# A change to a kernel

A Trainium2 kernel in Tile. Each change is traced through the code before it is run; then its result is given, and at the end why.

## The inputs

From the reference program:

~~~python
kernel_name = 'mk_adaln_ffn_d2_seqx_r4_0cfc04'
~~~

The reference program's inputs, by name, type and shape:

~~~text
x: float32 [128, 64, 512]
cond_2048: float32 [128, 512]
L0_cond_W_ih: float32 [512, 1536]
L0_cond_W_hh: float32 [512, 1536]
L0_cond_b_ih: float32 [1536]
L0_cond_b_hh: float32 [1536]
L0_ffn_weight: float32 [512, 512]
L0_ffn_bias: float32 [512]
L1_cond_b: float32 [512]
L1_ffn_gate_w: float32 [64, 512]
L1_ffn_w_gate: float32 [64, 512, 352]
L1_ffn_w_up: float32 [64, 512, 352]
L1_ffn_w_down: float32 [64, 352, 512]
L1_ffn_sw_gate: float32 [512, 704]
L1_ffn_sw_up: float32 [512, 704]
L1_ffn_sw_down: float32 [704, 512]
~~~

## The kernel

This version passes the check below.

~~~python
from contextlib import ExitStack
import concourse.bass as bass
import concourse.tile as tile
from concourse import mybir
from concourse.masks import make_identity
from concourse._compat import with_exitstack
F32 = mybir.dt.float32
BF16 = mybir.dt.bfloat16
I32 = mybir.dt.int32
F32R = mybir.dt.float32r
AF = mybir.ActivationFunctionType
ALU = mybir.AluOpType
AX = mybir.AxisListType
PSUM = bass.MemoryType.PSUM
DRAM = bass.MemoryType.DRAM
P = 128
B = 128
T = 64
D = 512
KD = D // P
NE = 64
TOPK = 6
CAP = 64
EI = 352
SI = 704
NT = B * T
NPAD = 64
TW = D + NE
DS = 32
NSL = D // 2 // DS
EPS = 1e-10
def expert_chunks():
    return [(c * P, min(P, EI - c * P)) for c in range((EI + P - 1) // P)]
@with_exitstack
def adaln_ffn_kernel(
    ctx: ExitStack,
    tc: tile.TileContext,
    x: bass.AP,
    xT: bass.AP,
    cond: bass.AP,
    taps: bass.AP,
    w_ih: bass.AP,
    w_hh: bass.AP,
    b_ih: bass.AP,
    b_hh: bass.AP,
    wfT: bass.AP,
    fbias: bass.AP,
    cbias: bass.AP,
    gateT: bass.AP,
    w_gate: bass.AP,
    w_up: bass.AP,
    w_down: bass.AP,
    sw_gate: bass.AP,
    sw_up: bass.AP,
    sw_down: bass.AP,
    out: bass.AP,
):
    nc = tc.nc
    dram = ctx.enter_context(tc.tile_pool(name="dram", bufs=1, space=DRAM))
    x1c = dram.tile([2 * NSL, T, B, DS], F32, name="x1c")
    tab = dram.tile([NT + NPAD, TW], F32, name="tab")
    tzd = dram.tile([2 * NSL, T, DS, T], F32, name="tzd")
    const = ctx.enter_context(tc.tile_pool(name="const", bufs=1))
    ident = const.tile([P, P], F32, name="ident")
    make_identity(nc, ident)
    cum = const.tile([P, T, NE], BF16, name="cum")
    cb = const.tile([P, D], F32, name="cb")
    nc.sync.dma_start(out=cb, in_=cbias.partition_broadcast(P))
    def load_rows(dst, src):
        nc.sync.dma_start(out=dst, in_=src.rearrange("(k p) n -> p k n", p=P))
    conv = ExitStack()
    cv = conv.enter_context(tc.tile_pool(name="cv", bufs=1, side="right"))
    cvx = conv.enter_context(tc.tile_pool(name="cvx", bufs=2, side="right"))
    tzs = []
    for i in range(2):
        tz = cv.tile([P, 2, DS, T], F32, name=f"tz{i}")
        for hf in range(2):
            nc.gpsimd.memset(tz[hf * T : (hf + 1) * T, 1 - hf], 0.0)
        tzs.append(tz)
    tab_t = tab[0:NT, :].rearrange("(b t) w -> t b w", t=T)
    out_t = out[0:NT, :].rearrange("(b t) d -> t b d", t=T)
    def toeplitz(q):
        i = nc.sync.dma_start(
            out=tzd[q],
            in_=bass.AP(taps.tensor, taps.offset + q * DS * 2 * T, [[1, T], [2 * T, DS], [1, T]]),
        )
        tc.keep_in_program_order(i)
    def load_toeplitz(sl):
        for hf in range(2):
            nc.sync.dma_start(
                out=tzs[sl % 2][hf * T : (hf + 1) * T, hf], in_=tzd[hf * NSL + sl]
            )
    with (
        tc.tile_pool(name="w0", bufs=1) as w0,
        tc.tile_pool(name="io0", bufs=3) as io0,
        tc.tile_pool(name="gi", bufs=2) as gip,
        tc.tile_pool(name="el0", bufs=2) as el0,
        tc.tile_pool(name="ps_gh", bufs=1, space=PSUM) as ps_gh,
        tc.tile_pool(name="ps_gi", bufs=2, space=PSUM) as ps_gi,
        tc.tile_pool(name="ps_f", bufs=1, space=PSUM) as ps_f,
        tc.tile_pool(name="ps_t0", bufs=2, space=PSUM) as ps_t0,
    ):
        zrow = w0.tile([NPAD, TW], F32, name="zrow")
        nc.gpsimd.memset(zrow, 0.0)
        nc.sync.dma_start(out=tab[NT : NT + NPAD, :], in_=zrow)
        nc.sync.dma_start(out=out[NT : NT + NPAD, :], in_=zrow[:, :D])
        xts, xns = {}, {}
        def load_x(t):
            xt = io0.tile([P, KD, B], F32, name="xt")
            nc.gpsimd.dma_start(out=xt, in_=xT[t])
            xn = io0.tile([P, D], F32, name="xn")
            nc.gpsimd.dma_start(out=xn, in_=x[:, t, :])
            xts[t], xns[t] = xt, xn
        h = el0.tile([P, D], F32, name="h")
        nc.sync.dma_start(out=h, in_=cond)
        load_x(0)
        wih = w0.tile([P, KD, 3 * D], F32, name="wih")
        load_rows(wih, w_ih)
        whh = w0.tile([P, KD, 3 * D], F32, name="whh")
        load_rows(whh, w_hh)
        bi = w0.tile([P, 3 * D], F32, name="bi")
        nc.sync.dma_start(out=bi, in_=b_ih.partition_broadcast(P))
        bh = w0.tile([P, 3 * D], F32, name="bh")
        nc.sync.dma_start(out=bh, in_=b_hh.partition_broadcast(P))
        nc.vector.tensor_add(bi[:, : 2 * D], bi[:, : 2 * D], bh[:, : 2 * D])
        fb = w0.tile([P, D], F32, name="fb")
        nc.sync.dma_start(out=fb, in_=fbias.partition_broadcast(P))
        wf = cvx.tile([P, B, DS], F32, name="xc").rearrange("p b e -> p (b e)")
        wf = wf[:, : KD * D].rearrange("p (k o) -> p k o", k=KD)
        load_rows(wf, wfT)
        ones = w0.tile([P, P], F32, name="ones")
        nc.gpsimd.memset(ones, 1.0)
        wfl = wf.rearrange("p k o -> p (k o)")
        part = w0.tile([P, T], F32, name="part")
        nc.vector.tensor_reduce(
            part, wfl.rearrange("p (a c) -> p a c", a=T), AX.X, ALU.add, apply_absolute_value=True
        )
        total = w0.tile([P, 1], F32, name="total")
        nc.vector.tensor_reduce(total, part, AX.X, ALU.add)
        ps_s = ps_f.tile([P, D], F32, name="psf")
        nc.tensor.matmul(ps_s[:, 0:1], ones, total, start=True, stop=True)
        scale = w0.tile([P, 1], F32, name="scale")
        nc.vector.tensor_scalar(scale, ps_s[:, 0:1], 1.0 / (D * D), None, ALU.mult)
        half = w0.tile([P, 1], F32, name="half")
        nc.vector.tensor_scalar(half, scale, EPS, 0.5, ALU.add, ALU.mult)
        nhalf = w0.tile([P, 1], F32, name="nhalf")
        nc.vector.tensor_scalar(nhalf, half, -1.0, None, ALU.mult)
        sgn = w0.tile([P, KD, D], F32R, name="sgn")
        for k in range(KD):
            neg = el0.tile([P, D], F32, name="r")
            nc.vector.tensor_scalar(neg, wf[:, k, :], nhalf, None, ALU.is_lt)
            nc.vector.scalar_tensor_tensor(sgn[:, k, :], wf[:, k, :], half, neg, ALU.is_gt, ALU.subtract)
        def input_gates(t):
            xt = xts.pop(t)
            g = gip.tile([P, 3 * D], F32, name="gi")
            for c in range(3):
                cols = slice(c * D, (c + 1) * D)
                ps = ps_gi.tile([P, D], F32, name="psgi")
                for k in range(KD):
                    nc.tensor.matmul(
                        ps, xt[:, k, :], wih[:, k, cols], start=(k == 0), stop=(k == KD - 1)
                    )
                nc.vector.tensor_add(g[:, cols], ps, bi[:, cols])
            return g
        def transposed(src):
            ps = ps_t0.tile([P, KD, B], F32, name="pst0")
            for k in range(KD):
                nc.tensor.transpose(ps[:, k, :], src[:, k * P : (k + 1) * P], ident)
            hT = el0.tile([P, KD, B], F32, name="hT")
            nc.scalar.copy(hT, ps)
            return hT
        def parts(hT):
            hi = el0.tile([P, KD, B], F32R, name="hhi")
            nc.scalar.copy(hi, hT)
            lo = el0.tile([P, KD, B], F32R, name="hlo")
            nc.vector.tensor_sub(lo, hT, hi)
            return hi, lo
        def ffn(t, pieces):
            xn = xns.pop(t)
            nc.gpsimd.tensor_add(xn, xn, fb)
            ps = ps_f.tile([P, D], F32, name="psf")
            for i, piece in enumerate(pieces):
                for k in range(KD):
                    nc.tensor.matmul(
                        ps,
                        piece[:, k, :],
                        sgn[:, k, :],
                        start=(i == 0 and k == 0),
                        stop=(i == 1 and k == KD - 1),
                    )
            x1 = io0.tile([P, D], F32, name="x1")
            nc.vector.scalar_tensor_tensor(x1, ps, scale, xn, ALU.mult, ALU.add)
            nc.sync.dma_start(out=out_t[t], in_=x1)
            nc.sync.dma_start(
                out=x1c[:, T - 1 - t, :, :].rearrange("q b e -> b q e"),
                in_=x1.rearrange("b (q e) -> b q e", e=DS),
            )
        hT = transposed(h)
        gi = input_gates(0)
        for t in range(T):
            if t + 1 < T:
                load_x(t + 1)
            if 2 <= t < 2 * NSL + 2:
                toeplitz(t - 2)
            ps_g = []
            for c in (0, 2, 1):
                ps = ps_gh.tile([P, D], F32, name=f"psgh{c}")
                for k in range(KD):
                    nc.tensor.matmul(
                        ps,
                        hT[:, k, :],
                        whh[:, k, c * D : (c + 1) * D],
                        start=(k == 0),
                        stop=(k == KD - 1),
                    )
                ps_g.append(ps)
            ps_r, ps_n, ps_z = ps_g
            r = el0.tile([P, D], F32, name="r")
            nc.vector.tensor_add(r, ps_r, gi[:, :D])
            nc.scalar.activation(r, r, AF.Sigmoid)
            n = el0.tile([P, D], F32, name="n")
            nc.vector.tensor_add(n, ps_n, bh[:, 2 * D :])
            nc.vector.tensor_mul(n, n, r)
            nc.vector.tensor_add(n, n, gi[:, 2 * D :])
            nc.scalar.activation(n, n, AF.Tanh)
            z = el0.tile([P, D], F32, name="z")
            nc.vector.tensor_add(z, ps_z, gi[:, D : 2 * D])
            nc.scalar.activation(z, z, AF.Sigmoid)
            h_new = el0.tile([P, D], F32, name="h")
            nc.vector.tensor_sub(h_new, h, n)
            nc.vector.tensor_mul(h_new, h_new, z)
            nc.vector.tensor_add(h_new, h_new, n)
            if t > 0:
                ffn(t - 1, pieces)
            if t + 1 < T:
                gi = input_gates(t + 1)
            h = h_new
            hT = transposed(h)
            pieces = parts(hT)
        ffn(T - 1, pieces)
    TH = T // 2
    hidp = [ctx.enter_context(tc.tile_pool(name="hid1", bufs=1))]
    hids = [None, hidp[0].tile([P, TH, D], F32, name="hid1")]
    first = ExitStack()
    hids[0] = first.enter_context(tc.tile_pool(name="hid0", bufs=1)).tile(
        [P, TH, D], F32, name="hid0"
    )
    def hid(t):
        return hids[t // TH][:, t % TH, :]
    cb_h = cb.rearrange("p (h d) -> p h d", h=2)
    with tc.tile_pool(name="ps_c", bufs=4, space=PSUM) as ps_c:
        for sl in range(NSL):
            load_toeplitz(sl)
            tz = tzs[sl % 2]
            xc = cvx.tile([P, B, DS], F32, name="xc")
            for hf in range(2):
                nc.sync.dma_start(out=xc[hf * T : (hf + 1) * T], in_=x1c[hf * NSL + sl])
            for g in range(DS // 4):
                ps = ps_c.tile([P, 4, 2, T], F32, name="psc")
                for j in range(4):
                    nc.tensor.matmul(
                        ps[:, j],
                        xc[:, :, g * 4 + j],
                        tz[:, :, g * 4 + j, :],
                        start=True,
                        stop=True,
                    )
                d = slice(sl * DS + g * 4, sl * DS + g * 4 + 4)
                for th in range(2):
                    nc.vector.tensor_tensor(
                        hids[th].rearrange("p t (h d) -> p t h d", h=2)[:, :, :, d],
                        ps[:, :, :, th * TH : (th + 1) * TH].rearrange("p j h t -> p t h j"),
                        cb_h[:, :, d].unsqueeze(1).to_broadcast([P, TH, 2, 4]),
                        ALU.add,
                    )
    conv.close()
    w1 = ctx.enter_context(tc.tile_pool(name="w1", bufs=1, side="right", reuse_waits="tile"))
    sh = ctx.enter_context(tc.tile_pool(name="sh", bufs=2, side="right"))
    ps_gu = ctx.enter_context(tc.tile_pool(name="ps_gu", bufs=2, space=PSUM))
    ps_y = ctx.enter_context(tc.tile_pool(name="ps_y", bufs=1, space=PSUM))
    gw = w1.tile([P, KD, NE], F32, name="gw")
    load_rows(gw, gateT)
    full = SI // P
    rest = SI - full * P
    swg = w1.tile([P, KD, full * P], F32, name="swg")
    load_rows(swg, sw_gate[:, : full * P])
    swu = w1.tile([P, KD, full * P], F32, name="swu")
    load_rows(swu, sw_up[:, : full * P])
    swr = w1.tile([P, KD, 2, rest], F32, name="swr")
    load_rows(swr[:, :, 0, :], sw_gate[:, full * P :])
    load_rows(swr[:, :, 1, :], sw_up[:, full * P :])
    swd = w1.tile([P, full, D], F32, name="swd")
    load_rows(swd, sw_down[: full * P, :])
    swdr = w1.tile([P, D], F32, name="swdr")
    for j in range(2):
        nc.sync.dma_start(out=swdr[j * rest : (j + 1) * rest, :], in_=sw_down[full * P :, :])
    NB = 2
    NI = T // NB
    def shared(i):
        t0 = i * NB
        th = t0 // TH
        rows = hids[th][:, t0 % TH : t0 % TH + NB, :].rearrange("p j (k b) -> p k j b", k=KD)
        aT = sh.tile([P, full, NB * P], F32, name="aT")
        for c in range(full):
            gu = ps_gu.tile([P, 2, NB * P], F32, name="gu")
            for w, sw in enumerate((swg, swu)):
                for k in range(KD):
                    nc.tensor.matmul(
                        gu[:, w, :],
                        sw[:, k, c * P : (c + 1) * P],
                        rows[:, k],
                        start=(k == 0),
                        stop=(k == KD - 1),
                    )
            sg = sh.tile([P, NB * P], F32, name="sg")
            nc.scalar.activation(sg, gu[:, 0, :], AF.Silu)
            nc.vector.tensor_mul(aT[:, c, :], sg, gu[:, 1, :])
            yield
        gu = ps_gu.tile([P, 2, NB * P], F32, name="gu")
        for k in range(KD):
            nc.tensor.matmul(
                gu[:, 0, :],
                swr[:, k].rearrange("p w n -> p (w n)"),
                rows[:, k],
                start=(k == 0),
                stop=(k == KD - 1),
            )
        sg = sh.tile([P, NB * P], F32, name="sg")
        nc.scalar.activation(sg[rest:], gu[:rest, 0, :], AF.Silu)
        aTr = sh.tile([P, P], F32, name="aTr")
        for j in range(NB):
            cols = slice(j * P, (j + 1) * P)
            nc.vector.tensor_mul(
                aTr[j * rest : (j + 1) * rest], sg[rest:, cols], gu[rest:, 0, cols]
            )
        ys = [ps_y.tile([P, D], F32, name=f"y{j}") for j in range(NB)]
        for j in range(NB):
            for c in range(full):
                nc.tensor.matmul(
                    ys[j],
                    aT[:, c, j * P : (j + 1) * P],
                    swd[:, c, :],
                    start=(c == 0),
                    stop=False,
                )
            yield
        for j in range(NB):
            half_ = slice(j * rest, (j + 1) * rest)
            nc.tensor.matmul(ys[j], aTr[half_], swdr[half_], start=False, stop=True)
        for j in range(NB):
            nc.vector.tensor_copy(hid(t0 + j), ys[j])
        yield
    def add_shared(i):
        for t in range(i * NB, i * NB + NB):
            nc.gpsimd.dma_start(out=out_t[t], in_=hid(t), accum_op=ALU.add)
    with (
        tc.tile_pool(name="sm", bufs=3) as sm,
        tc.tile_pool(name="ps_t1", bufs=2, space=PSUM) as ps_t1,
        tc.tile_pool(name="ps_l", bufs=2, space=PSUM) as ps_l,
    ):
        def route(t):
            ps = ps_t1.tile([P, KD, P], F32, name="pst1")
            for k in range(KD):
                nc.tensor.transpose(ps[:, k, :], hid(t)[:, k * P : (k + 1) * P], ident)
            hT = hid(t).rearrange("p (k b) -> p k b", k=KD)
            nc.vector.tensor_copy(hT, ps)
            lg = ps_l.tile([P, NE], F32, name="lg")
            for k in range(KD):
                nc.tensor.matmul(lg, hT[:, k, :], gw[:, k, :], start=(k == 0), stop=(k == KD - 1))
            nmax = sm.tile([P, 1], F32, name="nmax")
            nc.vector.tensor_reduce(nmax, lg, AX.X, ALU.max, negate=True)
            sc = sm.tile([P, NE + 2], F32, name="sc")
            nc.gpsimd.memset(sc[:, NE:], -1.0)
            ssum = sm.tile([P, 1], F32, name="ssum")
            nc.scalar.activation(sc[:, :NE], lg, AF.Exp, bias=nmax, accum_out=ssum)
            nc.vector.reciprocal(ssum, ssum)
            nc.vector.tensor_scalar(sc[:, :NE], sc[:, :NE], ssum, None, ALU.mult)
            nc.sync.dma_start(out=tab_t[t, :, D:], in_=sc[:, :NE])
            top = sm.tile([P, 8], F32, name="top")
            nc.vector.max(top, sc[:, :NE])
            nc.vector.memset(top[:, TOPK:], -1.0)
            rep = sm.tile([P, NE + 2], F32, name="rep")
            nc.vector.match_replace(rep, top, sc, -5.0)
            if t % TH == 0:
                nc.vector.tensor_scalar(cum[:, t, :], rep[:, :NE], -5.0, None, ALU.is_equal)
            else:
                nc.vector.scalar_tensor_tensor(
                    cum[:, t, :], rep[:, :NE], -5.0, cum[:, t - 1, :], ALU.is_equal, ALU.add
                )
        def put_rows(i):
            for t in (i * NB, i * NB + 1, TH + i * NB, TH + i * NB + 1):
                nc.sync.dma_start(out=tab_t[t, :, :D], in_=hid(t))
        put_rows(0)
        for i in range(NI // 2):
            if i + 1 < NI // 2:
                put_rows(i + 1)
            for t in range(i * NB, i * NB + NB):
                route(t)
            pieces = shared(i)
            next(pieces)
            for t in range(TH + i * NB, TH + i * NB + NB):
                route(t)
                next(pieces)
            for _ in pieces:
                pass
            add_shared(i)
        nc.vector.tensor_tensor(
            cum[:, TH:, :],
            cum[:, TH:, :],
            cum[:, TH - 1, :].unsqueeze(1).to_broadcast([P, TH, NE]),
            ALU.add,
        )
    first.close()
    slots = ctx.enter_context(tc.tile_pool(name="slots", bufs=1, reuse_waits="tile"))
    wex = ctx.enter_context(tc.tile_pool(name="wex", bufs=3, reuse_waits="tile"))
    ech = expert_chunks()
    efull = EI // P
    n_last = EI - efull * P
    def load_expert(e):
        wg = wex.tile([P, KD, EI], F32, name="wg")
        load_rows(wg, w_gate[e])
        wu = wex.tile([P, KD, EI], F32, name="wu")
        load_rows(wu, w_up[e])
        wd = wex.tile([P, len(ech), D], F32, name="wd")
        load_rows(wd[:, :efull, :], w_down[e, : efull * P, :])
        nc.sync.dma_start(out=wd[:n_last, efull, :], in_=w_down[e, efull * P :, :])
        return wg, wu, wd
    weights = {e: load_expert(e) for e in range(3)}
    NPAIR = NE // 2
    QB = 7
    NB_ = (NPAIR + QB - 1) // QB
    W = T + 2
    idxp = slots.tile([P, NPAIR], I32, name="idxp")
    idxo = slots.tile([CAP, NPAIR], I32, name="idxo")
    with (
        tc.tile_pool(name="cnt", bufs=1, reuse_waits="tile") as cn,
        tc.tile_pool(name="oh", bufs=2, reuse_waits="tile") as ohp,
        tc.tile_pool(name="le", bufs=2, reuse_waits="tile") as lep,
        tc.tile_pool(name="ps_b", bufs=1, space=PSUM) as ps_bp,
        tc.tile_pool(name="ps_n", bufs=3, space=PSUM) as ps_n,
    ):
        before = cn.tile([P, P], BF16, name="before")
        nc.gpsimd.memset(before, 1.0)
        nc.gpsimd.affine_select(
            out=before,
            in_=before,
            compare_op=ALU.is_gt,
            fill=0.0,
            base=0,
            pattern=[[1, P]],
            channel_multiplier=-1,
        )
        ci = cn.tile([P, 1], I32, name="ci")
        nc.gpsimd.iota(ci, pattern=[[0, 1]], base=0, channel_multiplier=1)
        bf = cn.tile([P, 1], F32, name="bf")
        nc.vector.tensor_copy(bf, ci)
        cf = cn.tile([P, 1], F32, name="cf")
        nc.vector.tensor_copy(cf, bf)
        nc.vector.tensor_scalar(cf[CAP:], cf[CAP:], float(CAP), None, ALU.subtract)
        c2i = cn.tile([P, CAP], I32, name="c2i")
        nc.gpsimd.iota(c2i, pattern=[[2, CAP]], base=0, channel_multiplier=0)
        c2 = cn.tile([P, CAP], BF16, name="c2")
        nc.vector.tensor_copy(c2, c2i)
        ps_b = ps_bp.tile([P, NE], F32, name="psb")
        nc.tensor.matmul(ps_b, before, cum[:, T - 1, :], start=True, stop=True)
        carry = cn.tile([P, NE], BF16, name="carry")
        nc.vector.tensor_scalar(carry, ps_b, float(CAP + 1), None, ALU.min)
        nrow = cn.tile([P, NE], BF16, name="nrow")
        nc.vector.tensor_copy(nrow, cum[:, T - 1, :])
        shift = cn.tile([P, NE], F32, name="shift")
        nc.vector.scalar_tensor_tensor(shift, carry, -2.0, nrow, ALU.mult, ALU.subtract)
        shiftb = cn.tile([P, NE], BF16, name="shiftb")
        nc.vector.tensor_scalar(shiftb, shift, 1.0, None, ALU.add)
        pos = cn.tile([P, W, NE], BF16, name="pos")
        nc.vector.tensor_tensor(
            pos[:, :T, :], cum, carry.unsqueeze(1).to_broadcast([P, T, NE]), ALU.add
        )
        nc.vector.memset(pos[:, T, :], 0.0)
        nc.vector.tensor_scalar(pos[:, T, :], pos[:, T, :], bf, None, ALU.add)
        nc.vector.memset(pos[:, T + 1, :], 1.0)
        cnt = cn.tile([P, NPAIR], F32, name="cnt")
        row = cn.tile([P, NPAIR], F32, name="row")
        one = cn.tile([P, NPAIR], F32, name="one")
        for g in range(NB_):
            q0, nq = g * QB, min(QB, NPAIR - g * QB)
            ex_ = slice(2 * q0, 2 * (q0 + nq))
            ne = 2 * nq
            far = ohp.tile([P, 2 * QB, CAP], BF16, name="far")
            nc.vector.tensor_tensor(
                far[:, :ne],
                shiftb[:, ex_].unsqueeze(2).to_broadcast([P, ne, CAP]),
                c2.unsqueeze(1).to_broadcast([P, ne, CAP]),
                ALU.add,
            )
            inrow = ohp.tile([P, 2 * QB, CAP], BF16, name="inrow")
            nc.scalar.activation(far[:, :ne], far[:, :ne], AF.Abs)
            nc.vector.tensor_tensor(
                inrow[:, :ne],
                far[:, :ne],
                nrow[:, ex_].unsqueeze(2).to_broadcast([P, ne, CAP]),
                ALU.is_lt,
            )
            found = ps_n.tile([P, QB, W], F32, name="found")
            for q in range(nq):
                for j in range(2):
                    nc.tensor.matmul(
                        found[j * CAP : (j + 1) * CAP, q, :],
                        inrow[:, 2 * q + j, :],
                        pos[:, :, 2 * (q0 + q) + j],
                        start=True,
                        stop=True,
                    )
            le = lep.tile([P, QB, T], F32, name="le")
            nc.vector.tensor_scalar(le[:, :nq], found[:, :nq, :T], cf, None, ALU.is_le)
            nc.vector.tensor_reduce(cnt[:, q0 : q0 + nq], le[:, :nq], AX.X, ALU.add)
            nc.vector.tensor_copy(row[:, q0 : q0 + nq], found[:, :nq, T])
            nc.vector.tensor_copy(one[:, q0 : q0 + nq], found[:, :nq, T + 1])
        nc.vector.scalar_tensor_tensor(cnt, row, float(T), cnt, ALU.mult, ALU.add)
        past = cn.tile([P, 1], F32, name="past")
        nc.vector.tensor_scalar(past, cf, float(NT - T), None, ALU.add)
        nc.vector.tensor_scalar(one, one, 1.0, past, ALU.subtract, ALU.mult)
        nc.vector.tensor_sub(cnt, cnt, one)
        nc.vector.tensor_copy(idxp, cnt)
        nc.vector.tensor_copy(idxo, idxp[CAP:, :])
    gat = ctx.enter_context(tc.tile_pool(name="gat", bufs=3, reuse_waits="tile"))
    ex = ctx.enter_context(tc.tile_pool(name="ex", bufs=2, reuse_waits="tile"))
    ps_t2 = ctx.enter_context(tc.tile_pool(name="ps_t2", bufs=1, space=PSUM))
    ps_g2 = ctx.enter_context(tc.tile_pool(name="ps_g2", bufs=1, space=PSUM))
    ps_y2 = ctx.enter_context(tc.tile_pool(name="ps_y2", bufs=1, space=PSUM))
    def gather(q):
        rows = gat.tile([P, TW], F32, name="rows")
        nc.gpsimd.indirect_dma_start(
            out=rows,
            out_offset=None,
            in_=tab,
            in_offset=bass.IndirectOffsetOnAxis(ap=idxp[:, q : q + 1], axis=0),
        )
        return rows
    halves = [slice(j * CAP, (j + 1) * CAP) for j in range(2)]
    gathered = {0: gather(0), 1: gather(1)}
    def expert_pair(q):
        for e in (2 * q + 3, 2 * q + 4):
            if e < NE:
                weights[e] = load_expert(e)
        if q + 2 < NPAIR:
            gathered[q + 2] = gather(q + 2)
        rows = gathered.pop(q)
        ws = [weights.pop(2 * q + j) for j in range(2)]
        rw = ex.tile([P, 1], F32, name="rw")
        for j in range(2):
            nc.vector.tensor_copy(rw[halves[j]], rows[halves[j], D + 2 * q + j : D + 2 * q + j + 1])
        ps = ps_t2.tile([P, KD, P], F32, name="pst2")
        for k in range(KD):
            nc.tensor.transpose(ps[:, k, :], rows[:, k * P : (k + 1) * P], ident)
        xeT = ex.tile([P, KD, P], F32, name="xeT")
        nc.vector.tensor_copy(xeT, ps)
        yield
        pg = ps_g2.tile([P, EI], F32, name="pg")
        pu = ps_g2.tile([P, EI], F32, name="pu")
        for which, acc in ((0, pg), (1, pu)):
            for k in range(KD):
                for j in range(2):
                    nc.tensor.matmul(
                        acc[halves[j]],
                        xeT[:, k, halves[j]],
                        ws[j][which][:, k, :],
                        start=(k == 0),
                        stop=(k == KD - 1),
                    )
        a = ex.tile([P, EI], F32, name="a")
        nc.scalar.activation(a, pg, AF.Silu)
        nc.vector.scalar_tensor_tensor(a, a, rw, pu, ALU.mult, ALU.mult)
        yield
        ps = ps_t2.tile([P, KD, P], F32, name="pst2")
        for c, (i0, n) in enumerate(ech):
            nc.tensor.transpose(ps[:n, c, :], a[:, i0 : i0 + n], ident)
        aeT = ex.tile([P, len(ech), P], F32, name="aeT")
        nc.vector.tensor_copy(aeT[:, :efull, :], ps[:, :efull, :])
        nc.vector.tensor_copy(aeT[:n_last, efull, :], ps[:n_last, efull, :])
        yield
        py = ps_y2.tile([P, D], F32, name="py")
        for c, (i0, n) in enumerate(ech):
            for j in range(2):
                nc.tensor.matmul(
                    py[halves[j]],
                    aeT[:n, c, halves[j]],
                    ws[j][2][:n, c, :],
                    start=(c == 0),
                    stop=(c == len(ech) - 1),
                )
        ys = ex.tile([P, D], F32, name="ys")
        nc.scalar.copy(ys, py)
        for j in range(2):
            nc.gpsimd.indirect_dma_start(
                out=out,
                out_offset=bass.IndirectOffsetOnAxis(
                    ap=(idxp[:CAP] if j == 0 else idxo)[:, q : q + 1], axis=0
                ),
                in_=ys[halves[j]],
                in_offset=None,
                compute_op=ALU.add,
            )
        yield
    def experts():
        for q in range(NPAIR):
            yield from expert_pair(q)
    routed = experts()
    SPREAD = 13
    slot = due = 0
    for i in range(NI // 2, NI):
        n = i - NI // 2
        for _ in shared(i):
            slot += 1
            while due < 4 * NPAIR and due * 8 * SPREAD < slot * 4 * NPAIR:
                next(routed)
                due += 1
        if n == SPREAD - 1:
            for p in range(NI // 2, i + 1):
                add_shared(p)
        elif n >= SPREAD:
            add_shared(i)
def kernel(**inputs):
    import numpy as np
    import concourse.bacc as bacc
    from concourse.bass_utils import run_bass_kernel_spmd
    def arr(a):
        return np.ascontiguousarray(np.asarray(a))
    x = np.asarray(inputs["x"])
    cond = np.asarray(inputs["cond_2048"])
    taps = np.zeros((D, 2 * T), cond.dtype)
    taps[:, T - 1 : 2 * T - 1] = cond[: B - T - 1 : -1].T
    ins = {
        "x": arr(x),
        "xT": arr(x.transpose(1, 2, 0).reshape(T, KD, P, B).transpose(0, 2, 1, 3)),
        "cond": arr(cond),
        "taps": taps,
        "w_ih": arr(inputs["L0_cond_W_ih"]),
        "w_hh": arr(inputs["L0_cond_W_hh"]),
        "b_ih": arr(inputs["L0_cond_b_ih"]),
        "b_hh": arr(inputs["L0_cond_b_hh"]),
        "wfT": arr(np.asarray(inputs["L0_ffn_weight"]).T),
        "fbias": arr(inputs["L0_ffn_bias"]),
        "cbias": arr(inputs["L1_cond_b"]),
        "gateT": arr(np.asarray(inputs["L1_ffn_gate_w"]).T),
        "w_gate": arr(inputs["L1_ffn_w_gate"]),
        "w_up": arr(inputs["L1_ffn_w_up"]),
        "w_down": arr(inputs["L1_ffn_w_down"]),
        "sw_gate": arr(inputs["L1_ffn_sw_gate"]),
        "sw_up": arr(inputs["L1_ffn_sw_up"]),
        "sw_down": arr(inputs["L1_ffn_sw_down"]),
    }
    nc = bacc.Bacc("TRN2", target_bir_lowering=False, num_devices=1)
    arrays, args = {}, []
    for name, a in ins.items():
        arrays[f"in_{name}_dram"] = a
        args.append(
            nc.dram_tensor(
                f"in_{name}_dram", a.shape, mybir.dt.from_np(a.dtype), kind="ExternalInput"
            ).ap()
        )
    args.append(nc.dram_tensor("out_0_dram", (NT + NPAD, D), F32, kind="ExternalOutput").ap())
    with tile.TileContext(nc) as tc:
        adaln_ffn_kernel(tc, *args)
    r = run_bass_kernel_spmd(nc, [arrays], core_ids=[0])
    return r.results[0]["out_0_dram"][:NT].reshape(B, T, D)
~~~

## The check

Each version is built for the chip and then run in the instruction-level simulator with its race detector on. The run must end, and the outputs must be finite and agree with the reference within bounds. A version can fail by a data race, a semaphore race, a deadlock, NaN or inf, wrong values, a read of memory that it has not written, or a refusal by the build. The simulator fills memory that was never written with NaN and refuses most reads of bytes that still belong to an earlier tile. Tile gives a tile its slot at its first write; tiles of one tag take their slots in the order in which the code first writes them, while other ready work may be reordered; a deadlock over slots is found when the kernel is built. The race detector takes semaphore waits and drains, with what follows from them, as order. Queue order serves between TensorE's matmuls and transposes, except in the row-tile case below; on another engine it does not order a compute instruction's write after an earlier compute instruction's read, whatever the distance. It also counts as data races, when nothing orders them, two engines on one PSUM bank and 32-partition quadrant, reads included; two matmuls from different row tiles of one tiling mode into one bank and quadrant; and two Pool instructions in which different Q7 cores both read or both write the same 16 partitions, the cores being counted from each operand's start partition. A wait on an engine's compute instruction covers its earlier compute instructions. Most reads of SBUF or PSUM bytes last written under another tensor's name are refused, padding included.

## Change 1, to the kernel above

~~~diff
--- before.py
+++ after.py
@@ -63,20 +63,22 @@
     const = ctx.enter_context(tc.tile_pool(name="const", bufs=1))
     ident = const.tile([P, P], F32, name="ident")
     make_identity(nc, ident)
-    cum = const.tile([P, T, NE], BF16, name="cum")
     cb = const.tile([P, D], F32, name="cb")
     nc.sync.dma_start(out=cb, in_=cbias.partition_broadcast(P))
     def load_rows(dst, src):
         nc.sync.dma_start(out=dst, in_=src.rearrange("(k p) n -> p k n", p=P))
     conv = ExitStack()
-    cv = conv.enter_context(tc.tile_pool(name="cv", bufs=1, side="right"))
-    cvx = conv.enter_context(tc.tile_pool(name="cvx", bufs=2, side="right"))
-    tzs = []
-    for i in range(2):
+    tzs, xcs = [], []
+    def conv_buffers(i):
+        cv = conv.enter_context(
+            tc.tile_pool(name=f"cv{i}", bufs=1, side="right", reuse_waits="tile")
+        )
         tz = cv.tile([P, 2, DS, T], F32, name=f"tz{i}")
         for hf in range(2):
             nc.gpsimd.memset(tz[hf * T : (hf + 1) * T, 1 - hf], 0.0)
         tzs.append(tz)
+        xcs.append(cv.tile([P, B, DS], F32, name=f"xc{i}"))
+    conv_buffers(0)
     tab_t = tab[0:NT, :].rearrange("(b t) w -> t b w", t=T)
     out_t = out[0:NT, :].rearrange("(b t) d -> t b d", t=T)
     def toeplitz(q):
@@ -90,46 +92,82 @@
             nc.sync.dma_start(
                 out=tzs[sl % 2][hf * T : (hf + 1) * T, hf], in_=tzd[hf * NSL + sl]
             )
+    HK = KD // 2
+    HD = D // 2
     with (
+        tc.tile_pool(name="io0", bufs=3) as io0,
+        tc.tile_pool(name="xp", bufs=2) as xpp,
+        tc.tile_pool(name="gi", bufs=9) as gip,
+        tc.tile_pool(name="gt", bufs=2) as gtp,
+        tc.tile_pool(name="el0", bufs=2) as el0,
         tc.tile_pool(name="w0", bufs=1) as w0,
-        tc.tile_pool(name="io0", bufs=3) as io0,
-        tc.tile_pool(name="gi", bufs=2) as gip,
-        tc.tile_pool(name="el0", bufs=2) as el0,
         tc.tile_pool(name="ps_gh", bufs=1, space=PSUM) as ps_gh,
-        tc.tile_pool(name="ps_gi", bufs=2, space=PSUM) as ps_gi,
+        tc.tile_pool(name="ps_gi", bufs=1, space=PSUM) as ps_gi,
         tc.tile_pool(name="ps_f", bufs=1, space=PSUM) as ps_f,
-        tc.tile_pool(name="ps_t0", bufs=2, space=PSUM) as ps_t0,
     ):
+        xps, xns = {}, {}
+        def load_pair(t):
+            xp = xpp.tile([P, 2, KD, B], F32, name="xp")
+            nc.gpsimd.dma_start(out=xp, in_=xT[t : t + 2].rearrange("t p k b -> p t k b"))
+            xps[t] = xp
+        def load_x(t):
+            xn = io0.tile([P, D], F32, name="xn")
+            nc.gpsimd.dma_start(out=xn, in_=x[:, t, :])
+            xns[t] = xn
+        load_pair(0)
+        h = el0.tile([P, D], F32, name="h")
+        wih = [w0.tile([P, KD, D], F32, name=f"wih{c}") for c in range(3)]
+        whh = [w0.tile([P, KD, D], F32, name=f"whh{c}") for c in range(3)]
+        bi = w0.tile([P, 3 * D], F32, name="bi")
+        bhn = w0.tile([P, D], F32, name="bhn")
+        fb = w0.tile([P, D], F32, name="fb")
+        xc0 = xcs[0].rearrange("p b e -> p (b e)")
+        bir = xc0[:1, KD * D : (KD + 3) * D]
+        nc.sync.dma_start(out=bir, in_=b_ih.unsqueeze(0))
+        bhr = tzs[0].rearrange("p h c t -> p (h c t)")[:1, : 3 * D]
+        nc.sync.dma_start(out=bhr, in_=b_hh.unsqueeze(0))
+        cols = [slice(c * D, (c + 1) * D) for c in range(3)]
+        load_rows(wih[0], w_ih[:, cols[0]])
+        nc.sync.dma_start(out=h, in_=cond)
+        load_rows(wih[2], w_ih[:, cols[2]])
+        load_pair(2)
+        load_rows(wih[1], w_ih[:, cols[1]])
+        for c in (0, 2, 1):
+            load_rows(whh[c], w_hh[:, cols[c]])
+        nc.sync.dma_start(out=fb, in_=fbias.partition_broadcast(P))
+        nc.sync.dma_start(out=cb, in_=cbias.partition_broadcast(P))
         zrow = w0.tile([NPAD, TW], F32, name="zrow")
         nc.gpsimd.memset(zrow, 0.0)
         nc.sync.dma_start(out=tab[NT : NT + NPAD, :], in_=zrow)
         nc.sync.dma_start(out=out[NT : NT + NPAD, :], in_=zrow[:, :D])
-        xts, xns = {}, {}
-        def load_x(t):
-            xt = io0.tile([P, KD, B], F32, name="xt")
-            nc.gpsimd.dma_start(out=xt, in_=xT[t])
-            xn = io0.tile([P, D], F32, name="xn")
-            nc.gpsimd.dma_start(out=xn, in_=x[:, t, :])
-            xts[t], xns[t] = xt, xn
-        h = el0.tile([P, D], F32, name="h")
-        nc.sync.dma_start(out=h, in_=cond)
-        load_x(0)
-        wih = w0.tile([P, KD, 3 * D], F32, name="wih")
-        load_rows(wih, w_ih)
-        whh = w0.tile([P, KD, 3 * D], F32, name="whh")
-        load_rows(whh, w_hh)
-        bi = w0.tile([P, 3 * D], F32, name="bi")
-        nc.sync.dma_start(out=bi, in_=b_ih.partition_broadcast(P))
-        bh = w0.tile([P, 3 * D], F32, name="bh")
-        nc.sync.dma_start(out=bh, in_=b_hh.partition_broadcast(P))
-        nc.vector.tensor_add(bi[:, : 2 * D], bi[:, : 2 * D], bh[:, : 2 * D])
-        fb = w0.tile([P, D], F32, name="fb")
-        nc.sync.dma_start(out=fb, in_=fbias.partition_broadcast(P))
-        wf = cvx.tile([P, B, DS], F32, name="xc").rearrange("p b e -> p (b e)")
-        wf = wf[:, : KD * D].rearrange("p (k o) -> p k o", k=KD)
+        ones = w0.tile([P, P], F32, name="ones")
+        nc.vector.memset(ones, 1.0)
+        def spread(dst, rows):
+            ps = ps_f.tile([P, D], F32, name="psf")
+            for i, row in enumerate(rows):
+                nc.tensor.matmul(
+                    ps, ones[:1, :], row, start=(i == 0), stop=(i == len(rows) - 1)
+                )
+            nc.scalar.copy(dst, ps)
+        spread(bi[:, cols[0]], [bir[:, cols[0]], bhr[:, cols[0]]])
+        spread(bi[:, cols[2]], [bir[:, cols[2]]])
+        spread(bi[:, cols[1]], [bir[:, cols[1]], bhr[:, cols[1]]])
+        spread(bhn, [bhr[:, cols[2]]])
+        wsum = {}
+        for c in (0, 2, 1):
+            w = wih[c]
+            w11, w12 = w[:, :HK, :HD], w[:, :HK, HD:]
+            w21, w22 = w[:, HK:, :HD], w[:, HK:, HD:]
+            t1 = w0.tile([P, HK, HD], F32, name=f"t1{c}")
+            nc.vector.tensor_sub(t1, w12, w11)
+            t2 = w0.tile([P, HK, HD], F32, name=f"t2{c}")
+            nc.vector.tensor_sub(t2, w22, t1)
+            nc.vector.tensor_sub(w12, w22, w12)
+            t4 = w0.tile([P, HK, HD], F32, name=f"t4{c}")
+            nc.vector.tensor_sub(t4, w21, t2)
+            wsum[c] = {1: w11, 2: w21, 3: w22, 4: t4, 5: t1, 6: t2, 7: w12}
+        wf = xc0[:, : KD * D].rearrange("p (k o) -> p k o", k=KD)
         load_rows(wf, wfT)
-        ones = w0.tile([P, P], F32, name="ones")
-        nc.gpsimd.memset(ones, 1.0)
         wfl = wf.rearrange("p k o -> p (k o)")
         part = w0.tile([P, T], F32, name="part")
         nc.vector.tensor_reduce(
@@ -150,20 +188,83 @@
             neg = el0.tile([P, D], F32, name="r")
             nc.vector.tensor_scalar(neg, wf[:, k, :], nhalf, None, ALU.is_lt)
             nc.vector.scalar_tensor_tensor(sgn[:, k, :], wf[:, k, :], half, neg, ALU.is_gt, ALU.subtract)
-        def input_gates(t):
-            xt = xts.pop(t)
-            g = gip.tile([P, 3 * D], F32, name="gi")
-            for c in range(3):
-                cols = slice(c * D, (c + 1) * D)
-                ps = ps_gi.tile([P, D], F32, name="psgi")
-                for k in range(KD):
+        gis = {}
+        def pair_operands(t):
+            xp = xps.pop(t)
+            x11, x12 = xp[:, 0, :HK], xp[:, 0, HK:]
+            x21, x22 = xp[:, 1, :HK], xp[:, 1, HK:]
+            s = xpp.tile([P, 3, HK, B], F32, name="xs")
+            s1, s2, s4 = s[:, 0], s[:, 1], s[:, 2]
+            nc.gpsimd.tensor_add(s1, x21, x22)
+            nc.gpsimd.tensor_sub(s2, s1, x11)
+            nc.gpsimd.tensor_sub(x21, x11, x21)
+            nc.gpsimd.tensor_sub(s4, x12, s2)
+            return {1: x11, 2: x12, 3: s4, 4: x22, 5: s1, 6: s2, 7: x21}
+        class Chunk:
+            def __init__(self, t, c, ops):
+                self.c, self.ops, self.ws = c, ops, wsum[c]
+                self.g = [gip.tile([P, 2, HD], F32, name="gi") for _ in range(2)]
+                gis[t, c], gis[t + 1, c] = (g.rearrange("p h d -> p (h d)") for g in self.g)
+                self.ps = {}
+            def product(self, n):
+                name, first = {
+                    1: ("psx", True),
+                    2: ("psx", False),
+                    6: ("psy", True),
+                    7: ("psw", True),
+                    4: ("psw", False),
+                    5: ("psz", True),
+                    3: ("psz", False),
+                }[n]
+                if first:
+                    self.ps[name] = ps_gi.tile([P, HD], F32, name=name)
+                ps = self.ps[name]
+                for k in range(HK):
                     nc.tensor.matmul(
-                        ps, xt[:, k, :], wih[:, k, cols], start=(k == 0), stop=(k == KD - 1)
+                        ps,
+                        self.ops[n][:, k, :],
+                        self.ws[n][:, k, :],
+                        start=(first and k == 0),
+                        stop=(k == HK - 1),
+                        skip_group_check=not first,
                     )
-                nc.vector.tensor_add(g[:, cols], ps, bi[:, cols])
-            return g
+                g0, g1 = self.g
+                add = nc.vector.tensor_add
+                both = ps.unsqueeze(1).to_broadcast([P, 2, HD])
+                b = bi[:, cols[self.c]].rearrange("p (h d) -> p h d", h=2)
+                if n == 1:
+                    self.p1 = gtp.tile([P, 2, HD], F32, name="p1")
+                    add(self.p1, both, b)
+                elif n == 6:
+                    self.u2 = gtp.tile([P, 2, HD], F32, name="u2")
+                    add(self.u2, both, self.p1)
+                elif n == 7:
+                    self.u3 = gtp.tile([P, HD], F32, name="u3")
+                    add(self.u3, ps, self.u2[:, 1])
+                elif n == 5:
+                    add(g1[:, 1], ps, self.u3)
+                elif n == 2:
+                    add(g0[:, 0], ps, b[:, 0])
+                elif n == 4:
+                    add(g1[:, 0], ps, self.u2[:, 0])
+                elif n == 3:
+                    add(g0[:, 1], ps, self.u2[:, 1])
+        def input_gates():
+            prev = None
+            for t in range(0, T, 2):
+                ops = pair_operands(t)
+                for c in (0, 2, 1):
+                    cur = Chunk(t, c, ops)
+                    for n in (1, 6, 7, 3, 2, 4, 5):
+                        which = prev if n == 3 else cur
+                        if which:
+                            which.product(n)
+                            yield
+                    prev = cur
+            prev.product(3)
+            yield
         def transposed(src):
-            ps = ps_t0.tile([P, KD, B], F32, name="pst0")
+            ps = ps_f.tile([P, D], F32, name="psf").rearrange("p (k b) -> p k b", k=KD)
             for k in range(KD):
                 nc.tensor.transpose(ps[:, k, :], src[:, k * P : (k + 1) * P], ident)
             hT = el0.tile([P, KD, B], F32, name="hT")
@@ -195,11 +296,16 @@
                 out=x1c[:, T - 1 - t, :, :].rearrange("q b e -> b q e"),
                 in_=x1.rearrange("b (q e) -> b q e", e=DS),
             )
+        stream = input_gates()
+        load_x(0)
+        for _ in range(21):
+            next(stream)
         hT = transposed(h)
-        gi = input_gates(0)
         for t in range(T):
             if t + 1 < T:
                 load_x(t + 1)
+            if t % 2 == 0 and 4 <= t + 4 < T:
+                load_pair(t + 4)
             if 2 <= t < 2 * NSL + 2:
                 toeplitz(t - 2)
             ps_g = []
@@ -207,24 +313,20 @@
                 ps = ps_gh.tile([P, D], F32, name=f"psgh{c}")
                 for k in range(KD):
                     nc.tensor.matmul(
-                        ps,
-                        hT[:, k, :],
-                        whh[:, k, c * D : (c + 1) * D],
-                        start=(k == 0),
-                        stop=(k == KD - 1),
+                        ps, hT[:, k, :], whh[c][:, k, :], start=(k == 0), stop=(k == KD - 1)
                     )
                 ps_g.append(ps)
             ps_r, ps_n, ps_z = ps_g
             r = el0.tile([P, D], F32, name="r")
-            nc.vector.tensor_add(r, ps_r, gi[:, :D])
+            nc.vector.tensor_add(r, ps_r, gis.pop((t, 0)))
             nc.scalar.activation(r, r, AF.Sigmoid)
             n = el0.tile([P, D], F32, name="n")
-            nc.vector.tensor_add(n, ps_n, bh[:, 2 * D :])
+            nc.vector.tensor_add(n, ps_n, bhn)
             nc.vector.tensor_mul(n, n, r)
-            nc.vector.tensor_add(n, n, gi[:, 2 * D :])
+            nc.vector.tensor_add(n, n, gis.pop((t, 2)))
             nc.scalar.activation(n, n, AF.Tanh)
             z = el0.tile([P, D], F32, name="z")
-            nc.vector.tensor_add(z, ps_z, gi[:, D : 2 * D])
+            nc.vector.tensor_add(z, ps_z, gis.pop((t, 1)))
             nc.scalar.activation(z, z, AF.Sigmoid)
             h_new = el0.tile([P, D], F32, name="h")
             nc.vector.tensor_sub(h_new, h, n)
@@ -232,13 +334,14 @@
             nc.vector.tensor_add(h_new, h_new, n)
             if t > 0:
                 ffn(t - 1, pieces)
-            if t + 1 < T:
-                gi = input_gates(t + 1)
+            for _ in range(11 - t % 2):
+                next(stream, None)
             h = h_new
             hT = transposed(h)
             pieces = parts(hT)
         ffn(T - 1, pieces)
     TH = T // 2
+    cum = ctx.enter_context(tc.tile_pool(name="cum", bufs=1)).tile([P, T, NE], BF16, name="cum")
     hidp = [ctx.enter_context(tc.tile_pool(name="hid1", bufs=1))]
     hids = [None, hidp[0].tile([P, TH, D], F32, name="hid1")]
     first = ExitStack()
@@ -247,12 +350,13 @@
     )
     def hid(t):
         return hids[t // TH][:, t % TH, :]
+    conv_buffers(1)
     cb_h = cb.rearrange("p (h d) -> p h d", h=2)
     with tc.tile_pool(name="ps_c", bufs=4, space=PSUM) as ps_c:
         for sl in range(NSL):
             load_toeplitz(sl)
             tz = tzs[sl % 2]
-            xc = cvx.tile([P, B, DS], F32, name="xc")
+            xc = xcs[sl % 2]
             for hf in range(2):
                 nc.sync.dma_start(out=xc[hf * T : (hf + 1) * T], in_=x1c[hf * NSL + sl])
             for g in range(DS // 4):
~~~

### Trace

1. The diff, hunk by hunk.
   - `cum` leaves `const`.
   - `cv`/`cvx` become `conv_buffers(i)`. It makes one right-side pool per index, holding `tz{i}` and `xc{i}`. Index 0 is built at the start and index 1 after phase 0.
   - The phase-0 pools are reordered. `gi` has 9 slots of `[P, 2, HD]`, and `xp` (tags `xp`, `xs`) and `gt` (`p1`, `u2`, `u3`) are new. `ps_gi` becomes four single-slot tags and `ps_t0` goes.
   - Weights are split per gate. The bias rows pass through `xc0` and `tz0` and are spread by matmul.
   - `wsum` holds Winograd combinations of `wih`.
   - `input_gates` becomes a generator over pairs of steps and gates, with product 3 delayed by one chunk.
   - Before the loop there are 21 `next(stream)`; inside it there are `11 - t % 2`.
   - `cum` is allocated after phase 0, and `xc = xcs[sl % 2]`.

2. PSUM in phase 0. `ps_gh` has psgh0, psgh2 and psgh1: 3 banks. `ps_gi` has psx, psy, psw and psz: 4. `ps_f` has psf: 1. That is 8 of 8 banks.

3. SBUF in phase 0, bytes per partition.
   - const 2560, cv0 32768, io0 12288, xp 2*(4096+3072)=14336, gi 18432, gt 10240, el0 28672.
   - w0: wih 24576, whh 24576, bi 6144, bhn 2048, fb 2048, zrow 2304, ones 512, nine t-tiles 18432, part 256, sgn 8192, plus four single columns. That is 89088 and a few small tiles.
   - The sum is 208384 plus those columns, against about 208 KiB. Even 128 bytes for each column leaves room.
   - In the convolution phase: 2560 + 8192 + 131072 + 65536 = 207360. It fits.

4. Do the borrowed bytes for bias rows collide?
   - `bir` is elements 2048 to 3583 of partition 0 of `xc0`; `wf` takes 0 to 2047. They are disjoint.
   - `bhr` is the first 1536 elements of partition 0 of `tz0`. That lies inside half 0, which is 2048 elements long. The memset at `hf=0` zeroes half 1 of partitions 0 to 63, so the zeros survive, and `load_toeplitz(0)` later overwrites the bias row. Both reads stay under the tile that was written. Closed.

5. Is the algebra right?
   - On the x side: s1 = x21+x22, s2 = s1-x11, s3 = x11-x21, s4 = x12-s2.
   - On the weight side: t1 = w12-w11, t2 = w22-t1, t3 = w22-w12, t4 = w21-t2, the last with its sign turned.
   - Then C11 = P1+P2, which is psx after product 2. C21 = P1+P6+P7+P4, which is psw after 4 plus u2. C22 = u3+P5. C12 = u2+P5+P3, which is psz after 3.
   - `nc.vector.tensor_sub(w12, w22, w12)` comes after t1 has read w12, and the x21 overwrite comes after s1. The identities hold.

6. Does accumulating after a read work? Product 2 runs with `start=False` onto psx, whose bits product 1 set. The PSUM page of the Trainium skill allows a synchronised read in the middle of a group. Each tag has its own bank, so no other start clears those bits. `psz` gets its next `start` at the following chunk's product 5, after the delayed product 3 in that same chunk. Closed.

7. Operand slots. `load_pair(4)` at t=0 needs the slot of pair 0. Products 1, 2, 4 and 7 of pair 0 are all issued within the first 20 advances, and the delayed product 3 reads `s4` in `xs`, not `xp`. So the slot frees. The third `xs` (pair 4) comes after the delayed product 3 of pair 0. No cycle appears.

8. Does every gate half exist when the recurrence reads it? Count the generator's yields over `for n in (1, 6, 7, 3, 2, 4, 5)`.
   - Chunk (0, c=0): at n=3 `prev` is None, so nothing runs and nothing yields. 6 yields.
   - Chunk (0, c=2): 7 yields, its fourth being product 3 of c=0. Running total 13.
   - Chunk (0, c=1): 7 yields, its fourth being product 3 of c=2. Running total 20.
   - Chunk (2, c=0): yield 21 is product 1, 22 is product 6, 23 is product 7, and 24 is product 3 of `prev`, which is chunk (0, c=1).

9. The prologue is `for _ in range(21): next(stream)`. It stops after product 1 of chunk (2, 0). Product 3 of chunk (0, 1) has not been issued.
   - Product 3 is the only writer of `g0[:, 1]`: `add(g0[:, 1], ps, self.u2[:, 1])`. For chunk (0, 1), `g0` is `gis[0, 1]`, so its columns 256 to 511 have no writer yet.
   - At t=0 the loop issues `nc.vector.tensor_add(z, ps_z, gis.pop((t, 1)))`, which reads all 512 columns.
   - The `for _ in range(11 - t % 2)` that would reach yield 24 stands below that add in the same trip. Tile takes dependencies from program order, so the late write becomes a write after that read. It cannot move ahead of it.

10. Could old bytes hide this? `gis[0, 1]` is the fifth `gi` tile out of 9 slots, so its slot has had no earlier tile, and the pool is among the first opened on its side. Its left half is written by product 2 and its right half by nothing. The read meets never-written bytes.

11. A middle trip and the last. At t=2p, 21+21p advances have been made, while product 3 of chunk (2p, 1) is advance 24+21p. The shortfall is 3 at every even t. For t=62 it is 672 made against the final 672 yields: 20+21*31 = 671, then the closing `prev.product(3)` is the 672nd. So the last pair alone is complete in time. At odd t the reads are of `g1`, written by products 4 and 5, which are done. So the faulty reads are at even t from 0 to 60, gate 1 only. The later ones would meet reused slots.

12. Remaining places. `cv1` opens after the phase-0 pools close; `tz1` is memset and loaded in complementary halves, and `xc1` is filled by two DMAs before use. `cum` is first written at t % TH == 0 without a read. The second load of `cb` writes the same bytes under Tile's order.

13. Weighing. The algebra, banks, space and slots close. The certain fault on every schedule is the z add at t=0, reading columns 256 to 511 of `gis[0, 1]` before their only writer. Those bytes hold the NaN fill, so a NaN in z is the other face of it, but the first event is the read of unwritten memory. The forecast is a refusal or report at that read.

Verdict before the run: it reads memory that it has not written, or goes out of bounds (chance of passing: 4 in 100).

### Result

The version read memory that it had not written, or went out of bounds.

~~~text
RuntimeError: Attempt to read data for sbuf tensor gi_260 (id: 55) accessed memory that's partially uninitialized
~~~

## Trying a fix

Steps 8 to 10 of the trace found this fault. The sbuf tensor `gi_260` fits `gis[0, 1]`, and "partially uninitialized" is its right half without product 3 at the z add. The repair must supply the three missing advances before t=0, which also closes the later even steps of step 11.

~~~diff
--- before.py
+++ after.py
@@ -299,5 +299,5 @@
         stream = input_gates()
         load_x(0)
-        for _ in range(21):
+        for _ in range(24):
             next(stream)
         hT = transposed(h)
~~~

At t=2p, 24+21p advances now stand before the z add, and product 3 of chunk (2p, 1) is exactly advance 24+21p. No extra `gi` tile is written before t=0; at most 7 of 9 are live. Operands of pair p are taken at advance 21p, in trip 2p-3, after their load in trip 2p-4. The last trips use `next(stream, None)`. What remains is a hidden fault in the convolution buffers, or rounding that alters routing. Chance of passing: 87 in 100.

The patched version passed the check.

The pass confirms the count and, within the simulator's checks, what the fault had hidden; the patched version was not run on a chip. The patch cures the fault. It moves three products from trip 0 into the prologue; the later products come three advances earlier, and trip 61 is left with 7 of its 10. Running product 3 in its own chunk, after the product 5 that opens `psz`, would also complete the gates within 21 advances. In the forecast, "exactly advance 24+21p" fails at t=62, where it is advance 672, and "in trip 2p-3" holds from p=2, as pairs 0 and 1 are taken in the prologue.

## Why change 1 failed

The deciding rule is Tile's: it takes dependencies from program order, so a write issued after a read cannot feed that read, however the other work is reordered. Before the change `gi = input_gates(0)` finished every column ahead of the loop, and each trip finished the next step's gates before that step began. A chip would be harmed too, by the same code order: gate z would use stale half rows at t=0 to 60, even.

The trace in hindsight. The trace's forecast was right. Steps 8 and 9 decided it: the 6+7+7 count, and the z add placed above the advances that write its right half. A recount gives 672 yields in all (96 chunks of 7 products), a shortfall of 3 at every even t up to 60, and 672 advances before t=62, as step 11 has it. The SBUF sums, 208384 and 207360, also come out, as do the 8 banks and the fifth `gi` tile. The patched version differs from the failing one in that count alone, so its pass bears out, for the simulator, the steps on slots, space, algebra and accumulating after a read. Step 10's fresh slot fits the message, which does not say which trip read it.

To carry over. When a computation is turned into a generator advanced by fixed counts, and one item's last write is delayed into a later item, count the yields up to that last write and compare them with the advances made before the first read and before each later trip's read.
